# A change to a kernel

A Trainium2 kernel in raw Bass. Each change is traced through the code before it is run; then its result is given, and at the end why.

## The inputs

From the reference program:

~~~python
kernel_name = 'mk_flamingo_gated_d4_seqx_r4_757df6'
~~~

The reference program's inputs, by name, type and shape:

~~~text
x: float32 [4, 512, 512]
itok_BxS_13_99985: int32 [4, 512]
ctx_2048: float32 [4, 512, 512]
mask_BxS2_ik0: int32 [4, 512]
g_xattn: float32 [4]
g_ffn: float32 [4]
L0_ffn_W_up: float32 [2048, 512]
L0_ffn_W_gate: float32 [2048, 512]
L0_ffn_W_down: float32 [512, 2048]
L1_xattn_Wq: float32 [512, 512]
L1_xattn_bq: float32 [512]
L1_xattn_Wkv: float32 [512, 1024]
L1_xattn_bkv: float32 [1024]
L1_xattn_Wp: float32 [512, 512]
L1_xattn_bp: float32 [512]
L1_ffn_w_gate: float32 [2048, 512]
L1_ffn_w_up: float32 [2048, 512]
L1_ffn_w_down: float32 [512, 2048]
L1_ffn_ln_weight: float32 [2048]
L2_xattn_Wq: float32 [512, 512]
L2_xattn_bq: float32 [512]
L2_xattn_Wk: float32 [512, 512]
L2_xattn_bk: float32 [512]
L2_xattn_Wv: float32 [512, 512]
L2_xattn_bv: float32 [512]
L2_xattn_Wo: float32 [512, 512]
L2_xattn_bo: float32 [512]
L2_xattn_ln_gamma: float32 [512]
L2_xattn_ln_beta: float32 [512]
L2_xattn_residual_scale: float32 []
L2_ffn_w_fc: float32 [2048, 512]
L2_ffn_w_proj: float32 [512, 2048]
L3_ffn_weight: float32 [512, 512]
L3_ffn_bias: float32 [512]
~~~

## The kernel

This version passes the check below. Parts that the changes do not touch are left out, as marked.

~~~python
from collections import namedtuple
from contextlib import ExitStack, contextmanager
import concourse.bass as bass
from concourse import mybir
ALU = mybir.AluOpType
# ... lines 6 to 11 stand in the diff
RADD = bass.bass_isa.ReduceOp.add
RMAX = bass.bass_isa.ReduceOp.max
P = 128
D = 512
DC = D // P
N = 2048
T = N // P
B = 4
GT = 512
G = N // GT
TG = GT // P
F = 2048
FC = F // P
H = 16
HD = D // H
E = 4
VOCAB = 25000
LN_EPS = 1e-5
ROUND = 12582912.0
PARTS = ((0, 0), (1, 0), (0, 1))
class Core:
    def __init__(self, nc, inputs):
        self.nc, self.i, self.stages, self.blocks = nc, inputs, 0, 0
Weights = namedtuple("Weights", ["up", "gate", "down"])
class Steps:
    def __init__(self, engine, sem):
        self.engine, self.sem, self.base, self.n = engine, sem, 0, 0
    def done(self, instruction):
        self.n += 1
        instruction.then_inc(self.sem, 1)
        self.engine.wait_ge(self.sem, self.base + self.n)
# ... lines 43 to 48 left out
    def loop(self, count, per):
        base, n = self.base, self.n
        with self.engine.Fori(0, count) as i:
            self.base, self.n = base + n + i * per, 0
            yield i
            assert self.n == per, self.n
        self.base, self.n = base, n + count * per
@contextmanager
def stage(k, *names):
    k.blocks += 1
    sems = [k.nc.alloc_semaphore(f"{n}_{k.blocks}") for n in names]
    with ExitStack() as ctx:
        k.stages += 1
        class Stage(namedtuple("Semaphores", names)):
            pass
        s = Stage(*sems)
        s.sb = lambda name, shape, dt: ctx.enter_context(k.nc.sbuf_tensor(f"s{k.stages}_{name}", shape, dt))
        s.block = ctx.enter_context(k.nc.Block())
        yield s
    k.nc.clear_and_free_semaphores(sems)
    k.nc.all_engine_barrier()
# ... lines 70 to 74 left out
def cols(i, n):
    return slice(i * n, (i + 1) * n)
def load_context(k, sp, out):
    k.context_loads += 1
    parts = k.context_parts.rearrange("p (l c n) -> p l c n", l=2, c=DC)
    sp.dma_start(out[:, :, :, 0:GT], parts[:, :, :, 0:GT]).then_inc(k.context_first, 16)
    sp.dma_start(out[:, :, :, GT:N], parts[:, :, :, GT:N]).then_inc(k.context_rest, 16)
def setup(k):
    with stage(k, "gates_loaded", "ident_step", "consts_ready") as s:
# ... lines 84 to 119 left out
def transposed_parts(k, out, source=None, tiles=None, T=T, load_x=False, context=None, prefetch=None, taken=False):
    R = 4
    with stage(k, "loaded0", "loaded1", "loaded2", "loaded3", "x_loaded", "stats_ready", "var_ready", "rstd_ready", "rows_ready", "hi_ready", "parts_ready", "turned",
# ... lines 123 to 132 left out
        if source is not None:
            rows_of = source.rearrange("(t p) d -> p t d", p=P)
            @s.block.sync
            def _(sp):
                if load_x:
                    sp.dma_start(k.x[:], k.x_in.rearrange("(t p) d -> p t d", p=P)).then_inc(s.x_loaded, 16)
                with sp.Fori(0, T // R) as i:
                    for u in range(R):
                        sp.wait_ge(s.copied, R * i + u + 1)
                        sp.dma_start(rows[:, u, :], rows_of[:, bass.ds(R * i + u, 1), :].squeeze(1)
# ... lines 143 to 156 left out
        def _(act):
            with act.Fori(0, T // R) as i:
# ... lines 159 to 166 left out
        def _(pool):
            if normalise:
                layernorm_root(k, s, pool)
            with pool.Fori(0, T // R) as i:
                for u in range(R):
# ... lines 172 to 174 left out
                    pool.tensor_tensor(part(u, 1), row(i, u), part(u, 0), ALU.subtract).then_inc(s.parts_ready, 1)
        @s.block.tensor
        def _(pe):
            with pe.Fori(0, T // R) as i:
# ... lines 179 to 186 left out
        def _(dve):
# ... lines 188 to 190 left out
            def normal(i, u):
                if u == 0:
                    dve.wait_ge(s.rstd_ready, i + 2)
                dve.tensor_scalar(rows[:, u, :], k.x[:, R * i + u, :], k.mv[:, R * i + u, 0:1],
                                  k.rstd[:, bass.ds(R * i + u, 1)], ALU.subtract, ALU.mult).then_inc(s.rows_ready, 1)
            def turn_of(i, more):
                for u in range(R):
                    dve.wait_ge(s.turned, R * i + u + 1)
                    dve.tensor_copy(out[:, :, :, bass.ds((R * i + u) * P, P)],
# ... lines 200 to 207 left out
            if T > R:
                with dve.Fori(0, T // R - 1) as i:
                    turn_of(i, True)
            turn_of(T // R - 1, False)
def routed_context(k, cT, rows, rows_loaded, tokens, places, weights_of):
    R = 4
    A = ROUTED
    RANKS, TOTALS, SOURCES = slice(0, E * T), slice(E * T, 2 * E * T), slice(2 * E * T, 2 * E * T + A)
    with stage(k, "ids_loaded", "loaded0", "loaded1", "loaded2", "loaded3", "hi_ready", "parts_ready", "turned", "copied",
# ... lines 217 to 221 left out
        ids = s.sb("ids", [T, P], I32)
        ids_f = s.sb("ids_f", [T, P], F32)
        earlier = s.sb("earlier", [P, P], F16)
        ones = s.sb("ones", [P, P], F16)
        number = s.sb("number", [P, T], I32)
        slot = s.sb("slot", [P, P], I32)
        number_f = s.sb("number_f", [P, T], F32)
        slot_f = s.sb("slot_f", [P, P], F32)
        above = s.sb("above", [P, E, T], F16)
# ... lines 231 to 259 left out
        def _(pool):
# ... lines 261 to 266 left out
            for t in range(T):
                pool.wait_ge(s.hi_ready, t + 1)
                pool.tensor_tensor(parts[:, t % R, 1, :], rows_in[:, t % R, :], parts[:, t % R, 0, :], ALU.subtract
# ... lines 270 to 387 left out
def experts(k, cT, rows, rows_loaded, tokens, weights_of, matrices, scales, numbers, spare):
    A = ROUTED
# ... lines 390 to 394 left out
    with stage(k, "context_stored", "stats_ready", "mv_ready", "var_ready", "power_ready", "rstd_ready", "normal_ready",
# ... lines 396 to 418 left out
        hid = s.sb("hid", [P, 2, 2, D], F16)
# ... lines 420 to 449 left out
        def _(pool):
            pool.memset(ones[:], 1.0).then_inc(s.ones_ready, 1)
            pool.memset(power[:], -0.5).then_inc(s.power_ready, 1)
            pool.wait_ge(s.power_ready, 1)
            def root(a):
# ... lines 455 to 459 left out
            def low(a):
                pool.wait_ge(s.hid_hi_ready, a + 1)
                pool.tensor_tensor(hid[:, a % 2, 1, :], prod[:, a % 2, :], hid[:, a % 2, 0, :], ALU.subtract
                                   ).then_inc(s.hid_ready, 1)
# ... lines 464 to 473 left out
        def _(pe):
# ... lines 475 to 482 left out
            def up(a):
                expert[a] = pe.value_load(weights_of[0:1, a:a + 1], min_val=0, max_val=E - 1)
                pe.wait_ge(s.rows_copied, a + 1)
                if a >= 2:
                    pe.wait_ge(s.prod_ready, a - 1)
                for m, (lw, lx) in enumerate(PARTS):
                    for c in range(DC):
                        i = pe.matmul(k.ps[:, UP[a % 2], :], hT[:, a % 2, lx, c, :], cT[:, lw, c, bass.ds(expert[a] * D, D)],
                                      start=(m == c == 0), stop=(m == 2 and c == DC - 1))
                i.then_inc(s.up_ready, 1)
            def turn_hidden(a):
                pe.wait_ge(s.hid_ready, a + 1)
# ... lines 495 to 499 left out
            def down(a):
                pe.wait_ge(s.hid_copied, a + 1)
                if a >= 2:
                    pe.wait_ge(s.y_ready, a - 1)
                for m, (lh, lw) in enumerate(PARTS):
                    for f in range(DC):
                        i = pe.matmul(k.ps[:, Y[a % 2], :], hidT[:, a % 2, lh, f, :], cT[:, lw, f, bass.ds(expert[a] * D, D)],
                                      start=(m == f == 0), stop=(m == 2 and f == DC - 1))
                i.then_inc(s.down_ready, 1)
            def add_up(m):
                if m == 0:
                    pe.wait_ge(s.ones_ready, 1)
                pe.wait_ge(s.sum_ready, m + 1)
                pe.matmul(k.ps[:, TOTAL, m:m + 1], ones[:], sums[:, m:m + 1], start=True, stop=True).then_inc(s.total_ready, 1)
# ... lines 514 to 526 left out
        def _(act):
            act.preload_act_table(ACT.Silu)
            def high(a):
# ... lines 530 to 547 left out
            for i in range(A + 2):
                if i < A:
# ... lines 550 to 556 left out
                    act.activation(hid[:, i % 2, 0, :], prod[:, i % 2, :], ACT.Copy).then_inc(s.hid_hi_ready, 1)
# ... lines 558 to 571 left out
        def _(dve):
# ... lines 573 to 579 left out
            def normalise(a):
# ... lines 581 to 584 left out
                dve.tensor_scalar(normal[:, a % 2, :], rows[:, a % ROWS_RING, :], mv[:, a % 4, 0:1], rstd[:, a % 4:a % 4 + 1],
                                  ALU.subtract, ALU.mult).then_inc(s.normal_ready, 1)
            def low(a):
# ... lines 588 to 601 left out
            def partial_sum(m):
                v.catch_up()
                v.done(dve.tensor_reduce(part2[:], part[:].rearrange("p (g n) -> p g n", g=SLAB // GROUP), AX.X, ALU.add))
                dve.tensor_reduce(sums[:, m:m + 1], part2[:], AX.X, ALU.add).then_inc(s.sum_ready, 1)
            def step_size(m):
                scale = scales[:, m:m + 1]
                dve.wait_ge(s.total_ready, m + 1)
# ... lines 609 to 621 left out
            for i in range(A + 1):
                if i + 1 < A:
                    copy_rows(i + 1)
                if i < A:
                    dve.wait_ge(s.silu_ready, i + 1)
                    if i >= 2:
                        dve.wait_ge(s.hid_ready, i - 1)
# ... lines 629 to 644 left out
def expert_rows_added(k, places, hT, matrices, numbers, factor, scale):
# ... lines 646 to 649 left out
    with stage(k, "x0_loaded", "x1_loaded", "x2_loaded", "x3_loaded", "got0", "got1", "got2", "got3", "got4", "got5", "got6",
# ... lines 651 to 669 left out
        def _(pool):
# ... lines 671 to 676 left out
            pool.memset(power[:], -0.5).then_inc(s.power_ready, 1)
            pool.wait_ge(s.power_ready, 1)
# ... lines 679 to 685 left out
        def _(dve):
            def add(t):
                x = k.x[:, t, :]
                if t % 4 == 0:
                    dve.wait_ge(x_loaded[t // 4], 16)
                dve.wait_ge(got[t % GR], 16 * (t // GR + 1))
                dve.tensor_tensor(x, x, got_y[:, t % GR, :], ALU.add).then_inc(s.added, 1)
# ... lines 693 to 696 left out
            def low(t):
# ... lines 698 to 746 left out
        def _(act):
            def copy_weights_of(t):
                for n in bank_range(t):
# ... lines 750 to 752 left out
                    bank = k.ps16[:, 4 + n % 4, :]
# ... lines 754 to 780 left out
def ternary_ffn(k, hT, w, scale, factor, ternary, fp8, int8):
    LAG, Q = 2, 4
    YB = 4
# ... lines 784 to 790 left out
    with stage(k, "ug_ready", "silu_ready", "prod_ready", "hi_ready", "hid_ready",
# ... lines 792 to 798 left out
        hid = s.sb("hid", [P, Q, 2, GT], F16)
# ... lines 800 to 808 left out
        y, bits = whole[:, 0, :].bitcast(F32), whole[:, 1, :].bitcast(F32)
# ... lines 810 to 827 left out
        def _(pool):
            for m in range(M):
                pool.wait_ge(s.sum_ready, m + 1)
                pool.partition_all_reduce(total[:, m:m + 1], sums[:, m:m + 1], P, RADD if m < M3 else RMAX
                                          ).then_inc(s.total_ready, 1)
        @s.block.tensor
        def _(pe):
            for g in range(G):
                def up(n):
                    pe.wait_ge(s.silu_ready, FC * g + max(n - 1, 0))
                    pe.wait_ge(s.prod_ready, FC * g + max(n - 1, 0))
                    for j, wt in enumerate((w.up, w.gate)):
                        for l in range(2):
                            for c in range(DC):
                                i = pe.matmul(k.ps[:, 2 * (n % 2) + j, :], wt[:, c, cols(n, P)],
                                              hT[:, l, c, cols(g, GT)], start=(l == c == 0),
                                              stop=(l == 1 and c == DC - 1))
                    i.then_inc(s.ug_ready, 1)
                def down(n):
                    if n == 0:
                        pe.wait_ge(s.y_used, TG * g)
                    pe.wait_ge(s.hid_ready, FC * g + n + 1)
                    for t in range(TG):
                        for l in range(2):
                            i = pe.matmul(k.ps[:, YB + t, :], hid[:, n % Q, l, cols(t, P)], w.down[:, n, :],
                                          start=(n == l == 0), stop=(n == FC - 1 and l == 1))
                    i.then_inc(s.hid_used, 1)
# ... lines 855 to 861 left out
        def _(act):
# ... lines 863 to 879 left out
            for g in range(G):
                def hi(n):
                    act.wait_ge(s.prod_ready, FC * g + n + 1)
                    act.wait_ge(s.hid_used, FC * g + max(n - Q + 1, 0))
                    act.activation(hid[:, n % Q, 0, :], prod[:, n % 3, :], ACT.Copy).then_inc(s.hi_ready, 1)
# ... lines 885 to 893 left out
        def _(dve):
# ... lines 895 to 904 left out
            def step_size(m):
                matrix, size, floor, add = matrices[m]
                v.catch_up()
                if m < M3:
                    v.done(dve.tensor_reduce(part2[:], part[:].rearrange("p (g n) -> p g n", g=SLAB // GROUP), AX.X,
                                             ALU.add))
                    dve.tensor_reduce(sums[:, m:m + 1], part2[:], AX.X, ALU.add).then_inc(s.sum_ready, 1)
                else:
                    dve.tensor_reduce(sums[:, m:m + 1], part[:, 0:SLABS], AX.X, ALU.max).then_inc(s.sum_ready, 1)
                dve.wait_ge(s.total_ready, m + 1)
# ... lines 915 to 928 left out
            def fp8_step(g, phase):
# ... lines 930 to 936 left out
                else:
                    v.catch_up()
                    buffer_free(g)
                    dve.tensor_tensor(numbers[:, g % 2, :], y, bits, ALU.subtract).then_inc(s.numbers_ready, 1)
# ... lines 941 to 1027 left out
def quantised_heads(k, src, w, bias, scale, sq=None, ints=None, parts=None, context=False):
# ... lines 1029 to 1143 left out
def quantised_values(k, cT, w, bias, values, sv):
    with stage(k, "bias_loaded", "vsteps", "projected", "biased", "numbers_ready", "turned", "copied") as s:
# ... lines 1146 to 1175 left out
        def _(act):
            act.wait_ge(s.bias_loaded, 16)
            for n in range(DC * G):
                o, g = n // G, n % G
                act.wait_ge(s.projected, n + 1)
                act.activation(vT[:, o, cols(g, GT)], k.ps[:, n % 4, :], ACT.Identity,
                               bias=bias_c[:, o:o + 1]).then_inc(s.biased, 1)
# ... lines 1183 to 1188 left out
        def _(dve):
            v = Steps(dve, s.vsteps)
            for o in range(DC):
# ... lines 1192 to 1198 left out
                dve.tensor_scalar(numbers[:, o % 2, :], vT[:, o, :], ROUND, None,
                                  ALU.subtract).then_inc(s.numbers_ready, 1)
def attention_quantised(k, qT, sq, kT, values, o):
# ... lines 1202 to 1207 left out
    with stage(k, "loaded0", "loaded1", "loaded2", "padded", "scored", "shift_ready", "exp_ready", "vsteps", "psteps",
# ... lines 1209 to 1330 left out
        def _(act):
            act.preload_act_table(ACT.Exp)
            def exp(n, u, half):
                act.wait_ge(s.scored, 2 * n + half + 1)
                act.activation(prob[:, u, cols(half, HALF)], pair(half).rearrange("p m n -> p (m n)"), ACT.Exp,
                               bias=shift[:, u:u + 1], scale=sq[:, bass.ds(n, 1)],
                               accum_out=z[:, half, bass.ds(n, 1)]).then_inc(s.exp_ready, 1)
# ... lines 1338 to 1355 left out
        def _(dve):
            v = Steps(dve, s.vsteps)
            def tops(n, u, quarters):
                for q in quarters:
                    dve.wait_ge(s.top_scored, 4 * n + q + 1)
                    dve.tensor_reduce(top4[:, u, q:q + 1], quarter_at(q), AX.X, ALU.max).then_inc(s.top_read, 1)
# ... lines 1362 to 1403 left out
def project_and_add(k, src, w, bias, gate):
    with stage(k, "bias_loaded", "bias_scaled", "bias_added", "projected", "added", "stats_ready", "mv_ready") as s:
# ... lines 1406 to 1408 left out
        def _(sp):
            sp.dma_start(bias_bc[:], bias.partition_broadcast(P)).then_inc(s.bias_loaded, 16)
# ... lines 1411 to 1465 left out
def copy_weights(k, s, act, weights, banks):
    for n in banks:
# ... lines 1468 to 1471 left out
        bank = k.ps16[:, 4 + n % 4, :]
# ... lines 1473 to 1476 left out
        else:
            act.activation(out[:, :, r * P:(r + 8 // C) * P].rearrange("p c (r n) -> p r c n", n=P),
                           bank.rearrange("p (r c n) -> p r c n", c=C, n=P), ACT.Copy).then_inc(s.weights_copied, 1)
# ... lines 1480 to 1482 left out
def quantised_rows(k, out, step, floor, weights, taken=False):
    R = 4
    with stage(k, "vsteps", "stats_ready", "var_ready", "rstd_ready", "numbers_ready", "turned", "copied",
# ... lines 1486 to 1502 left out
        def _(dve):
            v = Steps(dve, s.vsteps)
            layernorm_statistics(k, s, dve, taken)
            with v.loop(T // R, 3 * R + 2) as i:
# ... lines 1507 to 1523 left out
                for u in range(R):
                    dve.tensor_scalar(numbers[:, u, :], rows[:, u, :], ROUND, None,
                                      ALU.subtract).then_inc(s.numbers_ready, 1)
# ... lines 1527 to 1550 left out
def bit_ffn(k, xT, step, w, scale, gate):
    FW = 512
    NF = F // FW
    with stage(k, "lnw_loaded", "power_ready", "vsteps", "scales_ready", "ug_ready", "silu_ready", "hid_ready", "square_ready",
# ... lines 1555 to 1557 left out
        hid = s.sb("hid", [P, 2, F], F32)
# ... lines 1559 to 1589 left out
        def _(pe):
            def up(t):
                for f in range(NF):
                    n = NF * t + f
                    pe.wait_ge(s.hid_ready, n - 1 if f > 1 or not isinstance(t, int) or t else 0)
                    for j, wt in enumerate((w.gate, w.up)):
                        for c in range(DC):
                            m = pe.matmul(k.ps[:, 2 * (f % 2) + j, :], xT[:, c, bass.ds(t * P, P)],
                                          wt[:, c, cols(f, FW)], start=(c == 0), stop=(c == DC - 1))
                    m.then_inc(s.ug_ready, 1)
            def down(t, u):
                pe.wait_ge(s.y_used, t + 1)
                for half in range(2):
                    pe.wait_ge(s.copied, 2 * t + half + 3)
                    for m in range(8 * half, 8 * half + 8):
                        j = pe.matmul(k.ps[:, 6 + u, :], numT[:, u, m, :], w.down[:, m, :], start=(m == 0),
                                      stop=(m == FC - 1))
                j.then_inc(s.y_ready, 1)
# ... lines 1608 to 1622 left out
        def _(act):
            def up(t, u):
                act.wait_ge(s.scales_ready, t + 2)
                for f in range(NF):
                    n = NF * t + f
                    act.wait_ge(s.ug_ready, n + 1)
                    act.wait_ge(s.hid_ready, n - 1 if f > 1 or not isinstance(t, int) or t else 0)
                    act.activation(silu[:, f % 2, :], k.ps[:, 2 * (f % 2), :], ACT.Silu,
                                   scale=sg[:, u:u + 1]).then_inc(s.silu_ready, 1)
                act.wait_ge(s.hid_ready, NF * t + NF)
                act.activation(squares[:], hid[:, u, :], ACT.Square, accum_out=ss[:, u:u + 1]).then_inc(s.square_ready, 1)
# ... lines 1634 to 1643 left out
        def _(pool):
            pool.memset(minus_half[:], -0.5).then_inc(s.power_ready, 1)
            pool.wait_ge(s.power_ready, 1)
            pool.wait_ge(s.lnw_loaded, 16)
            with pool.Fori(0, T // 2) as i:
                for u in range(2):
                    t = 2 * i + u
                    for f in range(NF):
                        pool.wait_ge(s.hid_ready, NF * t + f + 1)
# ... lines 1653 to 1659 left out
        def _(dve):
            v = Steps(dve, s.vsteps)
            def product(t, u, f):
                n = NF * t + f
                dve.wait_ge(s.silu_ready, n + 1)
                dve.scalar_tensor_tensor(hid[:, u, cols(f, FW)], k.ps[:, 2 * (f % 2) + 1, :], su[:, bass.ds(t, 1)],
                                         silu[:, f % 2, :], ALU.mult, ALU.mult).then_inc(s.hid_ready, 1)
            def up(t, u):
                for f in range(NF):
                    product(t, u, f)
            def add(t, u):
                dve.wait_ge(s.y_ready, t + 1)
                x = k.x[:, bass.ds(t, 1), :].squeeze(1)
                dve.scalar_tensor_tensor(x, k.ps[:, 6 + u, :], ysc[:, u:u + 1], x, ALU.mult, ALU.add).then_inc(s.y_used, 1)
            def step_of(t, u, more):
# ... lines 1675 to 1677 left out
                dve.wait_ge(s.square_ready, t + 1)
# ... lines 1679 to 1711 left out
            dve.nop().then_inc(s.y_used, 2)
# ... lines 1713 to 1715 left out
def transposed_projection(k, src, wT, bias, parts, context=False):
    with stage(k, "bias_loaded", "projected", "biased", "hi_ready", "lo_ready") as s:
# ... lines 1718 to 1742 left out
        def _(act):
            act.nop().then_inc(s.biased, DC)
            act.wait_ge(s.bias_loaded, 16)
            with act.Fori(0, G) as g:
                for o in range(DC):
                    act.wait_ge(s.lo_ready, DC * g + o + 1)
                    act.wait_ge(s.projected, DC * g + o + 1)
                    act.activation(rows[:, o, :], k.ps[:, o, :], ACT.Identity,
                                   bias=bias_c[:, o:o + 1]).then_inc(s.biased, 1)
                for o in range(DC):
                    act.wait_ge(s.biased, DC * g + o + 1 + DC)
                    act.activation(parts[:, 0, o, bass.ds(g * GT, GT)], rows[:, o, :], ACT.Copy).then_inc(s.hi_ready, 1)
        @s.block.vector
        def _(dve):
            dve.nop().then_inc(s.lo_ready, DC)
            with dve.Fori(0, G) as g:
                for o in range(DC):
                    dve.wait_ge(s.hi_ready, DC * g + o + 1)
                    out = parts[:, 1, o, bass.ds(g * GT, GT)]
                    dve.tensor_tensor(out, rows[:, o, :], parts[:, 0, o, bass.ds(g * GT, GT)],
                                      ALU.subtract).then_inc(s.lo_ready, 1)
def value_projection(k, src, wT, bias, values):
    with stage(k, "bias_loaded", "projected", "added") as s:
        bias_bc = s.sb("bias_bc", [P, D], F32)
        @s.block.sync
        def _(sp):
            sp.dma_start(bias_bc[:], bias.partition_broadcast(P)).then_inc(s.bias_loaded, 16)
# ... lines 1770 to 1799 left out
def attention_clipped(k, qT, kT, values):
    SCALE = float(HD) ** -0.5
    LIMIT = 50.0 / SCALE
    S = D
# ... lines 1804 to 1807 left out
    A, R, LAG, LATE, INVERT, ROUNDED = 3, 5, 1, 3, 5, 9
    with stage(k, "even_loaded", "odd_loaded", "mask_loaded", "cap_steps", "scored", "clipped", "exp_ready", "mixed",
# ... lines 1810 to 1838 left out
        def _(pe):
# ... lines 1840 to 1869 left out
            for n in range(STEPS + LAG):
                if n + 2 < STEPS:
                    score(n + 2)
                if n >= LAG:
                    mix(n - LAG)
        @s.block.scalar
        def _(act):
# ... lines 1877 to 1892 left out
            def finished(n, late):
                m = (n - late) // KT
                return m if n >= late and (n - late) % KT == KT - 1 and m < ITEMS else None
            for n in range(STEPS + ROUNDED):
                if n < STEPS:
                    exp(n)
                m = finished(n, LATE)
# ... lines 1900 to 1905 left out
        def _(pool):
            pool.memset(ones[:], 1.0).then_inc(s.ones_ready, 1)
            for i in range(H // 4 * B):
# ... lines 1909 to 1916 left out
                pool.tensor_tensor(qT[:, 1, c, b * S:(b + 1) * S], out[:, i % 2, :], qT[:, 0, c, b * S:(b + 1) * S],
                                   ALU.subtract).then_inc(s.lo_ready, 1)
# ... lines 1919 to 1945 left out
def project_normalise_add(k, src, wT, gate):
    R = 4
    with stage(k, "rs_loaded", "bo_loaded", "gamma_loaded", "beta_loaded", "gamma_ready", "beta_ready", "rs_steps",
               "projected", "biased", "stats_ready", "mv_ready", "power_ready", "var_ready", "rstd_ready",
# ... lines 1950 to 1961 left out
        factor = s.sb("factor_d", [P, T], F32)
# ... lines 1963 to 1981 left out
        def _(act):
# ... lines 1983 to 1986 left out
            for t in range(T):
# ... lines 1988 to 1990 left out
                act.activation(norm[:, t % R, :], delta[:, t % R, :], ACT.Identity, bias=offset[:, t:t + 1],
                               scale=factor[:, t:t + 1]).then_inc(s.norm_ready, 1)
        @s.block.gpsimd
        def _(pool):
# ... lines 1995 to 1997 left out
            pool.memset(power[:], -0.5).then_inc(s.power_ready, 1)
            pool.wait_ge(s.power_ready, 1)
# ... lines 2000 to 2009 left out
        def _(dve):
# ... lines 2011 to 2016 left out
            for t in range(T + 3):
# ... lines 2018 to 2022 left out
                if 1 <= t <= T:
                    dve.wait_ge(s.rstd_ready, t)
                    dve.tensor_scalar(factor[:, t - 1:t], rstd[:, t - 1:t], rs[:, 0:1], None, ALU.mult
# ... lines 2026 to 2029 left out
                if 1 <= t <= T:
                    dve.wait_ge(s.factor_ready, t)
                    dve.tensor_scalar(offset[:, t - 1:t], mv[:, t - 1, 0:1], factor[:, t - 1:t], -1.0, ALU.mult, ALU.mult
# ... lines 2033 to 2044 left out
def fp8_round(v, dve, y, bits):
    v.done(dve.tensor_scalar(bits.bitcast(I32), y.bitcast(I32), 0x7F800000, None, ALU.bitwise_and))
    v.done(dve.tensor_scalar(bits, bits, 2.0 ** -6, 1.5 * 2.0 ** 20, ALU.max, ALU.mult))
    v.done(dve.tensor_tensor(y, y, bits, ALU.add))
def fp8_rows(k, out, scale, weights):
    R = 4
    with stage(k, "vsteps", "stats_ready", "var_ready", "rstd_ready", "max_ready", "spread", "total_ready", "numbers_ready",
# ... lines 2052 to 2056 left out
        bits = s.sb("bits", [P, R, D], F32)
# ... lines 2058 to 2072 left out
        def _(dve):
            v = Steps(dve, s.vsteps)
            layernorm_statistics(k, s, dve)
            for t in range(0, T, R):
                dve.wait_ge(s.rstd_ready, t // R + 2)
                for u in range(R):
                    v.later(dve.tensor_scalar(rows[:, u, :], k.x[:, t + u, :], k.mv[:, t + u, 0:1],
                                              k.rstd[:, t + u:t + u + 1], ALU.subtract, ALU.mult))
                v.catch_up()
                v.done(dve.tensor_reduce(amax[:, t:t + R], rows[:], AX.X, ALU.max, apply_absolute_value=True))
            dve.tensor_reduce(top[:], amax[:], AX.X, ALU.max).then_inc(s.max_ready, 1)
            dve.wait_ge(s.max_ready, 1)
            dve.tensor_copy(wide_top[:], top[:].broadcast_to([P, P])).then_inc(s.spread, 1)
            dve.wait_ge(s.total_ready, 1)
            v.done(dve.tensor_reduce(total[:], k.ps[:, 3, 0:P], AX.X, ALU.max))
# ... lines 2088 to 2090 left out
            with v.loop(T // R, R + 3) as i:
                for u in range(R):
                    t = R * i + u
                    v.later(dve.tensor_scalar(rows[:, u, :], k.x[:, t, :], k.mv[:, t, 0:1],
                                              fac[:, bass.ds(t, 1)], ALU.subtract, ALU.mult))
                v.catch_up()
                fp8_round(v, dve, rows[:].rearrange("p r d -> p (r d)"), bits[:].rearrange("p r d -> p (r d)"))
                dve.wait_ge(s.turned, R * i + 1)
                for u in range(R):
                    dve.tensor_tensor(numbers[:, u, :], rows[:, u, :], bits[:, u, :], ALU.subtract
                                      ).then_inc(s.numbers_ready, 1)
                dve.wait_ge(s.numbers_ready, R * i + R)
        @s.block.tensor
        def _(pe):
            pe.nop().then_inc(s.turned, 1)
            turn_weights(k, s, pe, weights, slabs, weight_banks(weights, 0, 1))
            pe.wait_ge(s.spread, 1)
            pe.matmul(k.ps[:, 3, 0:P], wide_top[:], k.ident32[:], start=True, stop=True).then_inc(s.total_ready, 1)
            with pe.Fori(0, T // R) as i:
                for u in range(R):
                    pe.wait_ge(s.numbers_ready, R * i + u + 1)
                    pe.wait_ge(s.copied, R * i + u + 1)
                    for c in range(DC):
                        j = pe.transpose(k.ps16[:, u, cols(c, P)], numbers[:, u, cols(c, P)], k.ident[:])
                    j.then_inc(s.turned, 1)
        @s.block.scalar
        def _(act):
            act.nop().then_inc(s.copied, R)
            copy_weights(k, s, act, weights, weight_banks(weights, 0, 1))
            with act.Fori(0, T // R) as i:
                for u in range(R):
                    act.wait_ge(s.turned, R * i + u + 2)
                    act.activation(out[:, :, bass.ds((R * i + u) * P, P)],
# ... lines 2124 to 2134 stand in the diff
        sxw = s.sb("sxw", [P, 1], F32)
        sh = s.sb("sh", [P, 1], F32)
# ... lines 2137 to 2213 stand in the diff
            dve.tensor_copy(wide_top[:], top[:].broadcast_to([P, P])).then_inc(s.spread, 1)
            v.done(dve.tensor_tensor(sxw[:], sx, sfc, ALU.mult))
            v.done(dve.tensor_tensor(factor[:], sproj, k.gate[:, gate:gate + 1], ALU.mult))
            dve.wait_ge(s.total_ready, 1)
            v.done(dve.tensor_reduce(total[:], k.ps[:, 7, 0:P], AX.X, ALU.max))
            v.done(dve.tensor_tensor(total[:], total[:], sxw[:], ALU.mult))
            v.done(dve.tensor_tensor(total[:], total[:], total[:], ALU.mult))
# ... lines 2221 to 2248 stand in the diff
    ONE = 1024.0
    TWO_ONES = float.fromhex("0x1.00c8000000000p+73")
    S = D
    KT = S // P
    ROWS = 3 * HD
    PAIRS = H // 2
    ITEMS = PAIRS * B
    OUTS = H // 4 * B
    START = (0, 512, 896, 1152)
    with stage(k, "q_loaded0", "q_loaded1", "q_loaded2", "q_loaded3", "k_loaded0", "k_loaded1",
               "shifted0", "shifted1", "shifted2", "shifted3", "ones_set", "consts_step", "consts_ready",
               "top_scored", "top_read", "hi_ready", "shift_ready", "shift_turned", "shift_copied", "scored",
               "exp_ready", "mixed", "evacuated", "sums_turned", "inverted", "num_turned", "weighed", "added") as s:
        q_loaded = s[0:4]
        k_loaded = s[4:6]
        shifted = s[6:10]
        RING = 8
        qs = s.sb("qs", [P, RING // 2, B, 2, S], F16)
        ones = s.sb("ones", [P, HD], F32)
        pick = s.sb("pick", [P, 4], F32)
        later = s.sb("later", [P, P], F16)
        laterT = s.sb("laterT", [P, P], F16)
        prob = s.sb("prob", [P, 2, 2, 1280], F32)
# ... lines 2272 to 2471 left out
        def _(dve):
            def tops(m, j):
                n = 2 * m + j
                for r, q in enumerate(TOPS):
                    dve.wait_ge(s.top_scored, 4 * n + (3 if q == 0 else r + 1))
                    dve.tensor_reduce(ntop[:, m % 2, j, q:q + 1], top_at[q], AX.X, ALU.max, negate=True
                                      ).then_inc(s.top_read, 1)
            def shifts(m):
# ... lines 2480 to 2485 left out
                dve.scalar_tensor_tensor(shift[:, m % 2, 1, :, :], ntop[:, m % 2, :, :], 1.0 / ONE,
                                         shift[:, m % 2, 0, :, :], ALU.mult, ALU.subtract).then_inc(s.shift_ready, 1)
# ... lines 2488 to 2499 left out
            for m in range(B):
                tops(m, 0)
                tops(m, 1)
# ... lines 2503 to 2514 left out
def int8_linear(k, xT, step, w, wscale, bias, gate):
    with stage(k, "bias_loaded", "bias_scaled", "bias_added", "spread", "scale_ready", "projected", "scaled",
# ... lines 2517 to 2522 left out
        def _(sp):
            sp.dma_start(bias_bc[:], bias.partition_broadcast(P)).then_inc(s.bias_loaded, 16)
# ... lines 2525 to 2530 left out
        def _(pe):
            pe.wait_ge(s.spread, DC)
            for c in range(DC):
                j = pe.matmul(k.ps[:, 7, cols(c, P)], ws_col[:, c, :], k.ident32[:], start=True, stop=True)
            j.then_inc(s.scale_ready, 1)
# ... lines 2536 to 2552 left out
        def _(dve):
            dve.nop().then_inc(s.scaled, 4)
            dve.nop().then_inc(s.x_ready, 1)
            for c in range(DC):
                dve.tensor_copy(ws_col[:, c, :], wscale[:, c:c + 1].broadcast_to([P, P])).then_inc(s.spread, 1)
            dve.wait_ge(s.scale_ready, 1)
            dve.tensor_scalar(ws_bc[:], k.ps[:, 7, :], k.gate[:, gate:gate + 1], None, ALU.mult).then_inc(s.spread, 1)
            dve.wait_ge(s.spread, DC + 1)
# ... lines 2561 to 2579 left out
        def sb(name, shape, dt):
            return ctx.enter_context(nc.sbuf_tensor(name, shape, dt))
# ... lines 2582 to 2587 left out
        k.scale = sb("scale", [P, 16], F32)
        k.ps = ctx.enter_context(nc.psum_tensor("ps", [P, 8, 512], F32))
# ... lines 2590 to 2599 left out
def layer0(k):
    with memory(k) as sb:
        wide = sb("w", [P, 3, FC * D], F16)
        hT = sb("hT", [P, 2, DC, N], F16)
        factor = sb("factor", [P, 1], F32)
        w = Weights(up=wide[:, 0, :].rearrange("p (c f) -> p c f", c=DC), gate=wide[:, 1, :].rearrange("p (c f) -> p c f", c=DC),
                    down=wide[:, 2, :].rearrange("p (c d) -> p c d", c=FC))
# ... lines 2607 to 2631 left out
        scale = float(HD) ** -0.5
# ... lines 2633 to 2652 left out
def layer1_ffn(k):
    with memory(k) as sb:
        w = Weights(up=sb("w_up", [P, DC, F], F16), gate=sb("w_gate", [P, DC, F], F16),
                    down=sb("w_down", [P, FC, D], F16))
        xT = sb("xT", [P, DC, N], F16)
# ... lines 2658 to 2680 left out
def layer2_ffn(k):
    with memory(k) as sb:
        wfc = sb("wfc", [P, DC, F], F16)
        wproj = sb("wproj", [P, FC, D], F16)
        xT = sb("xT", [P, DC, N], F16)
# ... lines 2686 to 2704 left out
def layer3_ffn(k):
    with memory(k) as sb:
        xT = sb("xT", [P, DC, N], F16)
# ... lines 2708 to 2732 left out
~~~

## The check

Each version is built for the chip and then run in the instruction-level simulator with its race detector on. The run must end, and the outputs must be finite and agree with the reference within bounds. A version can fail by a data race, a semaphore race, a deadlock, NaN or inf, wrong values, a read of memory that it has not written, or a refusal by the build. The simulator fills memory that was never written with NaN and refuses most reads of bytes that still belong to an earlier tile. The race detector takes semaphore waits and drains, with what follows from them, as order. Queue order serves between TensorE's matmuls and transposes, except in the row-tile case below; on another engine it does not order a compute instruction's write after an earlier compute instruction's read, whatever the distance. It also counts as data races, when nothing orders them, two engines on one PSUM bank and 32-partition quadrant, reads included; two matmuls from different row tiles of one tiling mode into one bank and quadrant; and two Pool instructions in which different Q7 cores both read or both write the same 16 partitions, the cores being counted from each operand's start partition. A wait on an engine's compute instruction covers its earlier compute instructions. Most reads of SBUF or PSUM bytes last written under another tensor's name are refused, padding included.

## Change 1, to the kernel above

~~~diff
--- before.py
+++ after.py
@@ -6,6 +6,7 @@
 ACT = mybir.ActivationFunctionType
 F32 = mybir.dt.float32
 F16 = mybir.dt.float16
+F8 = mybir.dt.float8e4
 I32 = mybir.dt.int32
 I16 = mybir.dt.int16
 AX = mybir.AxisListType
@@ -2124,11 +2125,14 @@
                                    k.ps16[:, u, 0:D].rearrange("p (c n) -> p c n", c=DC),
                                    ACT.Copy).then_inc(s.copied, 1)
 def fp8_ffn(k, xT, wfc, wproj, sx, sfc, sproj, gate):
-    with stage(k, "vsteps", "first_ready", "first_used", "max_ready", "spread", "total_ready", "scale_ready", "root_ready",
-               "power_ready", "a_ready", "relu_ready", "square_ready", "magic_ready", "sum_ready", "hid_ready",
+    PIECES = G * FC
+    EDGE = 128.0
+    LATE = 2
+    with stage(k, "vsteps", "first_ready", "first_used", "relu_ready", "max_ready", "spread", "total_ready", "scale_ready",
+               "root_ready", "power_ready", "square_ready", "low_ready", "high_ready", "above_ready", "hid_ready",
                "hid_used", "y_used") as s:
-        A, Q, LAG, YB = 4, 4, 3, 4
-        tops = s.sb("tops", [P, G * FC], F32)
+        A, Q, LAG = 4, 4, 2
+        tops = s.sb("tops", [P, PIECES], F32)
         top = s.sb("top", [P, 1], F32)
         wide_top = s.sb("wide_top", [P, P], F32)
         total = s.sb("total", [P, 1], F32)
@@ -2137,77 +2141,79 @@
         root = s.sb("root", [P, 1], F32)
         power = s.sb("power", [P, 1], F32)
         factor = s.sb("factor", [P, 1], F32)
-        relu = s.sb("relu", [P, A, GT], F32)
-        y = s.sb("y", [P, A, GT], F32)
-        bits = s.sb("bits", [P, A, GT], F32)
-        summed = s.sb("summed", [P, A, GT], F32)
-        hid = s.sb("hid", [P, Q, GT], F16)
+        minus_edge = s.sb("minus_edge", [P, 1], F32)
+        store = s.sb("store", [P, PIECES - LATE, GT], F32)
+        late = wfc.rearrange("p c f -> p (c f)")[:, 0:2 * LATE * GT].bitcast(F32)
+        spare = xT.rearrange("p c n -> p (c n)")
+        above = spare[:, 0:A * GT].rearrange("p (a n) -> p a n", a=A)
+        hid = spare[:, A * GT:(A + Q) * GT].rearrange("p (a n) -> p a n", a=Q)
+        low = spare[:, 4096:5120].bitcast(F8).rearrange("p (a n) -> p a n", a=A)
+        high = spare[:, 5120:6144].bitcast(F8).rearrange("p (a n) -> p a n", a=A)
+        def kept(i):
+            return store[:, i, :] if i < PIECES - LATE else late[:, cols(i - PIECES + LATE, GT)]
+        def y_bank(g, t):
+            return k.ps[:, 4 * (g % 2) + t, :]
         @s.block.tensor
         def _(pe):
-            def up(g, n, bank):
+            for i in range(PIECES):
+                g, n = i // FC, i % FC
+                if i >= 8:
+                    pe.wait_ge(s.first_used, i - 7)
+                    pe.wait_ge(s.relu_ready, i - 7)
                 for c in range(DC):
-                    i = pe.matmul(k.ps[:, bank, :], wfc[:, c, cols(n, P)], xT[:, c, bass.ds(g * GT, GT)],
+                    j = pe.matmul(k.ps[:, i % 8, :], wfc[:, c, cols(n, P)], xT[:, c, cols(g, GT)],
                                   start=(c == 0), stop=(c == DC - 1))
-                return i
-            with pe.Fori(0, G) as g:
-                for n in range(FC):
-                    pe.wait_ge(s.first_used, FC * g + max(n - 7, 0))
-                    up(g, n, n % 8).then_inc(s.first_ready, 1)
-            pe.wait_ge(s.first_used, G * FC)
+                j.then_inc(s.first_ready, 1)
+            pe.wait_ge(s.first_used, PIECES)
+            pe.wait_ge(s.relu_ready, PIECES)
             pe.wait_ge(s.spread, 1)
             pe.matmul(k.ps[:, 7, 0:P], wide_top[:], k.ident32[:], start=True, stop=True).then_inc(s.total_ready, 1)
-            with pe.Fori(0, G) as g:
-                def down(n):
-                    if n == 0:
-                        pe.wait_ge(s.scale_ready, 1)
-                        pe.wait_ge(s.y_used, TG * g)
-                    pe.wait_ge(s.hid_ready, FC * g + n + 1)
-                    for t in range(TG):
-                        i = pe.matmul(k.ps[:, YB + t, :], hid[:, n % Q, cols(t, P)], wproj[:, n, :],
-                                      start=(n == 0), stop=(n == FC - 1))
-                    i.then_inc(s.hid_used, 1)
-                for n in range(FC):
-                    pe.wait_ge(s.relu_ready, FC * g + max(n - A + 1, 0))
-                    up(g, n, n % A).then_inc(s.a_ready, 1)
-                    if n >= LAG:
-                        down(n - LAG)
-                for n in range(FC - LAG, FC):
-                    down(n)
+            pe.wait_ge(s.scale_ready, 1)
+            for i in range(PIECES):
+                g, n = i // FC, i % FC
+                if n == 0 and g >= 2:
+                    pe.wait_ge(s.y_used, TG * (g - 1))
+                pe.wait_ge(s.hid_ready, i + 1)
+                for t in range(TG):
+                    j = pe.matmul(y_bank(g, t), hid[:, i % Q, cols(t, P)], wproj[:, n, :],
+                                  start=(n == 0), stop=(n == FC - 1))
+                j.then_inc(s.hid_used, 1)
         @s.block.scalar
         def _(act):
+            for i in range(PIECES):
+                act.wait_ge(s.first_ready, i + 1 if i < PIECES - LATE else PIECES)
+                act.activation(kept(i), k.ps[:, i % 8, :], ACT.Relu).then_inc(s.relu_ready, 1)
             act.preload_act_table(ACT.Square)
+            act.wait_ge(s.relu_ready, PIECES)
             act.wait_ge(s.root_ready, 1)
-            with act.Fori(0, G) as g:
-                for n in range(FC):
-                    act.wait_ge(s.a_ready, FC * g + n + 1)
-                    act.activation(relu[:, n % A, :], k.ps[:, n % A, :], ACT.Relu).then_inc(s.relu_ready, 1)
-                    act.wait_ge(s.sum_ready, FC * g + max(n - A + 1, 0))
-                    act.wait_ge(s.relu_ready, FC * g + n + 1)
-                    act.activation(y[:, n % A, :], relu[:, n % A, :], ACT.Square,
-                                   scale=root[:, 0:1]).then_inc(s.square_ready, 1)
+            def above_edge(i):
+                act.wait_ge(s.high_ready, i + 1)
+                if i >= A:
+                    act.wait_ge(s.hid_ready, i - A + 1)
+                act.activation(above[:, i % A, :], high[:, i % A, :], ACT.Identity, bias=minus_edge[:, 0:1],
+                               scale=2.0).then_inc(s.above_ready, 1)
+            for i in range(PIECES):
+                act.activation(kept(i), kept(i), ACT.Square, scale=root[:, 0:1]).then_inc(s.square_ready, 1)
+                if i:
+                    above_edge(i - 1)
+            above_edge(PIECES - 1)
         @s.block.gpsimd
         def _(pool):
             pool.memset(power[:], -0.5).then_inc(s.power_ready, 1)
             pool.wait_ge(s.power_ready, 1)
+            pool.memset(minus_edge[:], -EDGE).then_inc(s.power_ready, 1)
+            pool.wait_ge(s.power_ready, 2)
             pool.wait_ge(s.scale_ready, 1)
             pool.tensor_tensor(root[:], sh[:], power[:], ALU.pow).then_inc(s.power_ready, 1)
-            pool.wait_ge(s.power_ready, 2)
+            pool.wait_ge(s.power_ready, 3)
             pool.tensor_tensor(root[:], root[:], sxw[:], ALU.mult).then_inc(s.root_ready, 1)
-            with pool.Fori(0, G) as g:
-                for n in range(FC):
-                    pool.wait_ge(s.hid_ready, FC * g + max(n - A + 1, 0))
-                    pool.wait_ge(s.magic_ready, FC * g + n + 1)
-                    pool.tensor_tensor(summed[:, n % A, :], y[:, n % A, :], bits[:, n % A, :],
-                                       ALU.add).then_inc(s.sum_ready, 1)
         @s.block.vector
         def _(dve):
             v = Steps(dve, s.vsteps)
-            with dve.Fori(0, G) as g:
-                for n in range(FC):
-                    dve.wait_ge(s.first_ready, FC * g + n + 1)
-                    dve.tensor_reduce(tops[:, bass.ds(g * FC + n, 1)], k.ps[:, n % 8, :], AX.X,
-                                      ALU.max).then_inc(s.first_used, 1)
-            dve.wait_ge(s.first_used, G * FC)
+            for i in range(PIECES):
+                dve.wait_ge(s.first_ready, i + 1)
+                dve.tensor_reduce(tops[:, i:i + 1], k.ps[:, i % 8, :], AX.X, ALU.max).then_inc(s.first_used, 1)
+            dve.wait_ge(s.first_used, PIECES)
             v.done(dve.tensor_reduce(top[:], tops[:], AX.X, ALU.max))
             dve.tensor_scalar(top[:], top[:], 0.0, None, ALU.max).then_inc(s.max_ready, 1)
             dve.wait_ge(s.max_ready, 1)
@@ -2221,28 +2227,35 @@
             dve.tensor_scalar(sh[:], total[:], 1.0 / 448.0, 1e-6, ALU.mult, ALU.max).then_inc(s.scale_ready, 1)
             dve.wait_ge(s.scale_ready, 1)
             v.done(dve.tensor_tensor(factor[:], factor[:], sh[:], ALU.mult))
-            with v.loop(G, FC) as g:
-                def magic(n):
-                    dve.wait_ge(s.square_ready, FC * g + n + 1)
-                    v.done(dve.tensor_scalar(bits[:, n % A, :].bitcast(I32), y[:, n % A, :].bitcast(I32), 0x7F800000,
-                                             None, ALU.bitwise_and))
-                    dve.tensor_scalar(bits[:, n % A, :], bits[:, n % A, :], 2.0 ** -6, 1.5 * 2.0 ** 20, ALU.max,
-                                      ALU.mult).then_inc(s.magic_ready, 1)
-                def finish(n):
-                    dve.wait_ge(s.hid_used, FC * g + max(n - Q + 1, 0))
-                    dve.wait_ge(s.sum_ready, FC * g + n + 1)
-                    dve.tensor_tensor(hid[:, n % Q, :], summed[:, n % A, :], bits[:, n % A, :],
-                                      ALU.subtract).then_inc(s.hid_ready, 1)
-                for n in range(FC):
-                    magic(n)
-                    if n:
-                        finish(n - 1)
-                finish(FC - 1)
+            def split(i):
+                dve.wait_ge(s.square_ready, i + 1)
+                if i >= A:
+                    dve.wait_ge(s.above_ready, i - A + 1)
+                dve.tensor_scalar(high[:, i % A, :], kept(i), EDGE, 0.5, ALU.max, ALU.mult, saturate=False
+                                  ).then_inc(s.high_ready, 1)
+                if i >= A:
+                    dve.wait_ge(s.hid_ready, i - A + 1)
+                dve.tensor_scalar(low[:, i % A, :], kept(i), EDGE, None, ALU.min, saturate=False
+                                  ).then_inc(s.low_ready, 1)
+            def finish(i):
+                if i >= Q:
+                    dve.wait_ge(s.hid_used, i - Q + 1)
+                dve.wait_ge(s.low_ready, i + 1)
+                dve.wait_ge(s.above_ready, i + 1)
+                dve.tensor_tensor(hid[:, i % Q, :], low[:, i % A, :], above[:, i % A, :], ALU.add).then_inc(s.hid_ready, 1)
+            def add(g):
                 dve.wait_ge(s.hid_used, FC * (g + 1))
                 for t in range(TG):
                     x = k.x[:, TG * g + t, :]
-                    dve.scalar_tensor_tensor(x, k.ps[:, YB + t, :], factor[:, 0:1], x, ALU.mult,
-                                             ALU.add).then_inc(s.y_used, 1)
+                    dve.scalar_tensor_tensor(x, y_bank(g, t), factor[:, 0:1], x, ALU.mult, ALU.add).then_inc(s.y_used, 1)
+            for i in range(PIECES + LAG):
+                if i < PIECES:
+                    split(i)
+                if i >= LAG:
+                    finish(i - LAG)
+                if i >= FC + LAG + 1 and (i - LAG - 1) % FC == 0:
+                    add((i - LAG - 1) // FC - 1)
+            add(G - 1)
 def attention_causal(k, qT, ks, ctx, keys_loaded, ctx_loaded, gate):
     SCALE = float(HD) ** -0.5
     MASKED = -10000.0 / SCALE
~~~

### Trace

1. The diff, hunk by hunk.
 - `F8 = mybir.dt.float8e4` is added.
 - The `stage` names change: `a_ready`, `magic_ready`, `sum_ready` go; `low_ready`, `high_ready`, `above_ready` come.
 - `relu`, `y`, `bits`, `summed`, `hid` give way to `store` [P, 62, 512] F32, `late` inside `wfc`, and `above`, `hid`, `low`, `high` inside `xT`; `minus_edge` is new.
 - Tensor: `up` runs once over 64 pieces and banks `i % 8`; `down` uses `y_bank`, banks 0-3 or 4-7.
 - Scalar: Relu now evacuates the first pass into `kept(i)`, then Square in place, then `above_edge`.
 - Pool: `minus_edge` memset added, `power_ready` runs to 3, the sum loop is removed.
 - Vector: unrolled maxima, then `split`, `finish`, `add`.

2. Space. `store` is 62 x 2048 = 126976 B per partition. `xT` is 4 x 2048 x 2 = 16384, and `wfc` and `wproj` are 16384 each. `k.x`, as indexed, is 16 x 512 x 4 = 32768. That gives 208896 B. The Trainium skill puts usable SBUF at about 208 KiB, which leaves about 3,900 B. Named small tensors: `tops` 256, `wide_top` 512, about nine [P, 1] of 4 B (32 each if padded, 288), `k.scale` 64; `ident` and `ident32`, if [P, P], 256 and 512. That is about 1.9 KB. The rest of `memory` is left out, so the total is tight but nothing printed exceeds it.

3. Aliased bytes. `spare` is 8192 F16 elements: `above` 0-2047, `hid` 2048-4095, `low` 4096-5119 viewed as 2048 F8 = 4 x 512, `high` 5120-6143. These do not overlap. Can they be written while an up matmul still reads `xT`? The first write is `split(0)` on Vector, after `dve.wait_ge(s.total_ready, 1)`. That increment is on a matmul issued after all 64 up groups, and TensorE completes in order. So every read of `xT` has ended. The names remain `xT` and `wfc`, so no foreign tensor name arises.

4. `late` is `wfc` flat 0-2047, 1024 F32, two pieces of 512. It covers all of c=0, which every up piece reads. Pieces 62 and 63 wait `first_ready` for 64 before Relu writes there, so the reads have ended. That closes it.

5. First-pass banks. Piece 8 reuses bank 0 after `first_used >= 1` and `relu_ready >= 1`; piece 63 reuses bank 7 after both reach 56, which covers piece 55. TensorE is therefore ordered behind both readers. What orders the two readers against each other? Vector does `dve.wait_ge(s.first_ready, i + 1)` then `tensor_reduce(tops[:, i:i + 1], k.ps[:, i % 8, :]...)`. Scalar does `act.wait_ge(s.first_ready, i + 1 ...)` then `act.activation(kept(i), k.ps[:, i % 8, :], ACT.Relu)`. For i=0, both are released when `first_ready` reaches 1, and both read bank 0 on all four quadrants. Scalar has no wait on `first_used`, and Vector has none on `relu_ready`, anywhere in the first pass.

6. Could another wait order them indirectly? At i=8, TensorE waits on both, so piece 8 follows both reads of piece 0; that says nothing of their mutual order. For a middle piece, i=30: bank 6, `first_ready >= 31` on both, the same position. For i=62, Scalar waits for 64 and Vector for 63; Vector's read of bank 6 may still be under way when Scalar starts. Nothing orders any of the 64 pairs.

7. Is a read with a read an offence? The Trainium skill's PSUM page says that every pairing of ScalarE and VectorE accesses on one bank and quadrant raises PSUM_COLLISION, a read with a read included. The check counts two engines on one bank and quadrant as a data race, reads included. Before the change, only Vector read the first-pass banks; Scalar's read was of a second computed copy. So the fault is new and stands from the first piece.

8. Second-pass order. `split(4)` waits `above_ready >= 1` before overwriting `high` slot 0, and `hid_ready >= 1` before `low` slot 0. `above_edge(4)` waits `hid_ready >= 1`, which is `finish(0)` at loop i=2. `finish(4)` waits `hid_used >= 1`. At i=63 the forms are `above_ready >= 60` and `hid_ready >= 60`. Square in place waits `relu_ready >= 64` first. All are ordered.

9. Deadlock question: `add(0)` falls at i=19, where (19-3) % 16 = 0, after `finish(17)`; it needs `hid_used` 16, available from 18 finished pieces. `add(1)` falls at 35, `add(2)` at 51, `add(3)` after the loop. TensorE at g=2 waits `y_used >= 4`, met by `add(0)`; at g=3 it waits for 8, met by `add(1)`. No cycle. Banks 0-3 and 4-7 alternate, so down matmuls stay off those being added. Vector's read of bank 7 for `total` precedes `scale_ready`, which TensorE awaits.

10. Values. y reaches about 448. `high = max(y, 128) * 0.5` reaches 224, and twice it minus 128 plus `min(y, 128)` rebuilds the rounded y; halving keeps the three-bit mantissa. The Trainium skill here does not give the F8 range or the handling of `saturate=False`, so a refusal of that argument cannot be excluded. `power_ready` values 1, 2, 3 match memset, memset, pow. `minus_edge` is written before `root_ready`, which Scalar awaits before its first `above_edge`.

11. Weighing: the unordered Scalar and Vector reads of one PSUM bank are present on all 64 pieces under every schedule the waits allow. The tight space and the new F8 arguments are only possible build refusals. The forecast is a data race, a PSUM bank conflict between `ACT.Relu` and `tensor_reduce` in the first pass.

Verdict before the run: it fails with a data race (chance of passing: 5 in 100).

### Result

The version failed with a data race.

~~~text
PsumBankConflict: PSUM bank conflict (core 0): Activation READ(ps) and the earlier DVE READ(ps) both use PSUM bank 0, partitions 0-31, and nothing orders them: the earlier instruction is DVE instruction #3911 and engine Activation is only synchronized with DVE instructions through #3910.
Prior Instruction I-20725 : DVE TensorReduce wait:S[first_ready_29]>=1 out=[dt.float32@s40_tops_set:[[64, 128], [1, 1]]] in=[dt.float32@ps_set:[[4096, 128], [1, 512]]] op=AluOpType.max axis=AxisListType.X  update:S[first_used_29]++1
Current Instruction I-20330 : ACT Activation wait:S[first_ready_29]>=1 out=[dt.float32@s40_store_set:[[31744, 128], [1, 512]]] in=[dt.float32@ps_set:[[4096, 128], [1, 512]], 0, 1, 0] func=ActivationFunctionType.Relu  update:S[relu_ready_29]++1
~~~

## Trying a fix

Steps 5 to 7 found this fault: Activation's Relu and DVE's `TensorReduce` #3911 both read bank 0 on `first_ready_29` >= 1, while Activation is synchronized only through #3910. Relu of piece `i` needs `first_used >= i + 1`, beside its existing `first_ready` wait, which still protects `late`.

~~~diff
--- before.py
+++ after.py
@@ -2183,4 +2183,5 @@
             for i in range(PIECES):
                 act.wait_ge(s.first_ready, i + 1 if i < PIECES - LATE else PIECES)
+                act.wait_ge(s.first_used, i + 1)
                 act.activation(kept(i), k.ps[:, i % 8, :], ACT.Relu).then_inc(s.relu_ready, 1)
             act.preload_act_table(ACT.Square)
~~~

Each Relu now follows the reduce of its own piece, and TensorE reuses the bank only after both. No cycle arises: Vector's maxima wait on TensorE alone, and piece 63 needs counts of 56, which both readers reach first. Space gains nothing, and the version already built. The remaining risk is a second fault in the float8 split or in left-out code; the ring waits and the arithmetic recount cleanly, so a pass is likely. Chance of passing: 88 in 100.

The patched version passed the check.

The run confirms that no bank conflict or other fault the check can find remains, and that the outputs stay within bounds; the patched version was not run on a chip. The patch cures the fault and keeps the whole change. It gives up the overlap of Scalar's and Vector's reads of one piece. TensorE's waits on `first_used` in and after the first pass are now implied by its waits on `relu_ready`, and harmless.

## Why change 1 failed

The deciding rule comes from the check as stated and from the Trainium skill's PSUM page: two engines on one bank and 32-partition quadrant must be ordered, reads included. Before the change, Vector alone read the first-pass banks; in the second pass Scalar's Relu read banks 0-3 and Vector banks 4-7. On a chip, overlapping reads would raise `PSUM_COLLISION` and mostly return wrong data. This kernel on a chip: not run.

The trace in hindsight. The forecast was right, by the right cause. Steps 5, 6 and 7 decided it, and they hold.

In step 2, "about nine [P, 1]" recounts to eight printed in the stage: `top`, `total`, `sxw`, `sh`, `root`, `power`, `factor`, `minus_edge`, so 256 B padded instead of 288. Step 2 rested on left-out allocations. The message's row of 31744 elements confirms 62 x 512 for `store`, and reaching simulation settles the space doubt.

It also settles step 10's doubt that `saturate=False` might be refused. Step 10's rounding argument was partly a guess; the patched version's pass shows that the values stay within bounds in the simulator.

To carry over. When a change gives a PSUM bank a second reader on another engine, check that a wait, direct or through other engines, orders the two reads wherever they share a 32-partition quadrant; the same holds when either access is a write. A producer that waits for both readers before reusing the bank does not by itself order the two reads against each other.
